# A change to a kernel

A Trainium2 kernel in raw Bass. Each change is traced through the code before it is run; then its result is given, and at the end why.

## The inputs

From the reference program:

~~~python
kernel_name = 'mk_perceiver_d1_seqx_r4_670a15'
~~~

The reference program's inputs, by name, type and shape:

~~~text
x: float32 [4, 256, 256]
ctx_1024: float32 [4, 4096, 256]
L0_xattn_w1_w: float32 [256, 256]
L0_xattn_w1_b: float32 [256]
L0_xattn_w2_w: float32 [256, 512]
L0_xattn_w2_b: float32 [256]
L0_attn_q_w: float32 [256, 256]
L0_attn_q_b: float32 [256]
L0_attn_k_w: float32 [256, 256]
L0_attn_k_b: float32 [256]
L0_attn_v_w: float32 [256, 256]
L0_attn_v_b: float32 [256]
L0_attn_o_w: float32 [256, 256]
L0_attn_o_b: float32 [256]
L0_ffn_gate_w: float32 [8, 256]
L0_ffn_wg: float32 [8, 1024, 256]
L0_ffn_wu: float32 [8, 1024, 256]
L0_ffn_wd: float32 [8, 256, 1024]
~~~

## The kernel

This version passes the check below. Parts that the changes do not touch are left out, as marked.

~~~python
import concourse.bass as bass
from concourse import mybir
from contextlib import ExitStack
F32 = mybir.dt.float32
F32R = mybir.dt.float32r
I32 = mybir.dt.int32
BF16 = mybir.dt.bfloat16
ALU = mybir.AluOpType
ACT = mybir.ActivationFunctionType
X_AXIS = mybir.AxisListType.X
P = 128
BATCH, NTOK, D = 4, 256, 256
# ... lines 13 to 17 left out
DC = D // P
KT = KEYS // P
BANK = 512
# ... lines 21 to 25 left out
HEADS, DH, WIN = 16, 16, 64
HPC = P // DH
KEY0 = [0, P - WIN]
STRIPS = 3
UNITS = [(t, hc) for t in range(2) for hc in range(DC)]
QUAD = 32
QUADS = P // QUAD
SIDES = 2
GROUPS = SIDES
WORK = [(b, u) for b in range(BATCH) for u in range(len(UNITS))]
LOOK = 3
GROUP0 = [GROUPS * n for n in range(len(WORK) + 1)]
E, INNER, TOPK = 8, 1024, 2
# ... lines 39 to 50 left out
KEPT = STRIPS * HEADS * QUAD
# ... lines 52 to 56 left out
ROWS_HEADS = [len(UNITS), 2 * len(UNITS), 3 * len(UNITS), len(WORK) - 2, len(WORK)]
# ... lines 58 to 61 left out
SETUP_AT, SETUP_BANK = CHUNKS - 3, [6, 7, 3, 3]
LATE_STATS, LATE_ROOT, LATE_NORM, LATE_TURN, LATE_COPY = 4, 10, [9, 11], 12, 14
FIRST_AT, SECOND_AT = [1, 2, 3, 5], [4, 6, 7, 8]
# ... lines 65 to 70 stand in the diff
PARTS = 3
FILL_AT = {0: (2, 0), 1: (2, 1), 2: (1, 2), 3: (1, 3), 5: (3, 0), 6: (3, 1), 7: (2, 2), 8: (2, 3), 9: (3, 2), 10: (3, 3)}
FILL_ORDER = [(0, 0), (0, 1), (0, 2), (0, 3), (1, 0), (1, 1)] + list(FILL_AT.values())
# ... lines 74 to 79 left out
def perceiver(nc, x, ctx, ctx_cols, first_weights, w2_b, second_weights, third_weights, o_b, up_weights, down_weights, out):
    stack = ExitStack()
    with stack:
        def sb(name, cols, dt=F32):
            return stack.enter_context(nc.sbuf_tensor(name, [P, cols], dt))
        def sem(name):
            return stack.enter_context(nc.semaphore(name))
# ... lines 87 to 90 left out
        region_w = sb("region_w", RAW * DC * BANK)
# ... lines 92 to 100 left out
        raw = [region_w[:, n * DC * BANK:(n + 1) * DC * BANK].rearrange("p (c n) -> p c n", c=DC) for n in range(RAW)]
        xn01 = [scores[s][:, (CHUNKS - 1) * BANK:].rearrange("p (t d) -> p t d", t=TPB) for s in range(2)]
        qT_f, k_side_f, v_wide_f, sl0, sl1, sl2, sl3 = cut(region_a, [DC * TOK, SIDES * DC * TOK, BATCH * KEPT] + [HPC * P] * 4)
        qT = qT_f.rearrange("p (c n) -> p c n", c=DC)
        k_side = k_side_f.rearrange("p (a c n) -> p a c n", a=SIDES, c=DC)
        local = [s.rearrange("p (h k) -> p h k", h=HPC) for s in (sl0, sl1, sl2, sl3)]
        _, pT_f, _, headsT_f = cut(region_s, [TILES * D, 4 * BANK, DC * TOK, DC * TOK])
        pT = pT_f.rearrange("p (r k n) -> p r k n", r=4, k=TPG)
        v_wide = v_wide_f.rearrange("p (t h n) -> p t h n", t=BATCH * STRIPS, h=HEADS)
        headsT = headsT_f.rearrange("p (c n) -> p c n", c=DC)
# ... lines 111 to 115 left out
        x3n = x3n_f.rearrange("p (t d) -> p t d", t=TILES)
        place_row = place_row_f.bitcast(BF16).rearrange("p (i r) -> p i r", i=PICKS)
# ... lines 118 to 123 stand in the diff
        xr_t = sb("residual", TILES * D)
        xr = xr_t[:, :].rearrange("p (t d) -> p t d", t=TILES)
# ... lines 126 to 131 left out
        wide_parts = two_parts("wide", (SPLIT + 1) * DC * BANK)
        turned_parts = two_parts("turned", 2 * BANK)
        ctxT_hi, ctxT_lo = [t[:, 0:SPLIT * DC * BANK].rearrange("p (r c n) -> p r c n", r=SPLIT, c=DC) for t in wide_parts]
        val_hi, val_lo = [t[:, 0:SPLIT * DC * BANK].rearrange("p (r k d) -> p r k d", r=VALS, k=PAIR) for t in wide_parts]
        late_rows = sb("late_rows", TPB * D)[:, :].rearrange("p (t d) -> p t d", t=TPB)
        xn = [*xn01, late_rows, late_rows]
        bf_hi, bf_lo = [t[:, SPLIT * DC * BANK:].rearrange("p (n c k) -> p n c k", n=2, c=DC) for t in wide_parts]
        pT_hi, pT_lo = [t[:, :].rearrange("p (r k n) -> p r k n", r=2, k=PAIR) for t in turned_parts]
        w_hi, w_lo = [t[:, 0:RING * DC * BANK].rearrange("p (r c n) -> p r c n", r=RING, c=DC) for t in wide_parts]
# ... lines 141 to 143 left out
        qwT, kwT, vwT, owT, gwT, qbc, kbc, vbc = cut(third_sb, [DC * D] * 4 + [DC * E] + [DC] * 3)
        qwT, kwT, vwT, owT, gwT = [part.rearrange("p (c n) -> p c n", c=DC) for part in (qwT, kwT, vwT, owT, gwT)]
        gate = sb("centred_gate", DC * E)[:, :].rearrange("p (c e) -> p c e", c=DC)
        even_share, gate_mean = sb("even_share", P), sb("gate_mean", E)
        ident = sb("ident", P)
# ... lines 149 to 158 left out
        head_rows = sb("head_rows", HPC)
# ... lines 160 to 162 left out
        obr = sb("ob_rows", D)
# ... lines 164 to 172 left out
        linv = sb("inv_sums", TPB)
        oT_t = sb("cross_outT", DC * NTOK)[:, :]
# ... lines 175 to 182 stand in the diff
        level = sb("level_with_top", TILES * E)[:, :].rearrange("p (t e) -> p t e", t=TILES)
        nth = sb("choices", TOPK * BLOCKS * E, BF16)[:, :].rearrange("p (n t e) -> p n t e", n=TOPK, t=BLOCKS)
# ... lines 185 to 206 left out
        psum = stack.enter_context(nc.psum_tensor("psum", [P, 8 * BANK], F32))
        bank = [psum[:, n * BANK:(n + 1) * BANK] for n in range(8)]
        mean_sum = bank[6][:, BANK - E:BANK]
# ... lines 210 to 212 left out
        first_loaded, b2_loaded, second_loaded, third_loaded = sem("first_loaded"), sem("b2_loaded"), sem("second_loaded"), sem("third_loaded")
        ob_loaded = sem("ob_loaded")
# ... lines 215 to 221 left out
        queries_high, queries_ready = sem("queries_high"), sem("queries_ready")
# ... lines 223 to 231 left out
        shifting, bias2_ready = sem("shifting"), sem("bias2_ready")
        rstd_ready, x2_turned, x2T_ready, biased = sem("rstd_ready"), sem("x2_turned"), sem("x2T_ready"), sem("biased")
# ... lines 234 to 240 stand in the diff
        p3_done, p3_act = sem("p3_done"), sem("p3_act")
        gate_centred, behind_scaled = sem("gate_centred"), sem("behind_scaled")
# ... lines 243 to 271 left out
        def seen_scores():
            return psum[:, 0:QUADS * BANK].rearrange("p (j n) -> p j n", j=QUADS)[:, :, 0:SIDES * P].rearrange(
                "p j (a k) -> p j a k", a=SIDES)
        def values_of(b, a, strips):
            return v_wide[:, b * STRIPS:(b + 1) * STRIPS][:, strips, a::SIDES, a * DH:(a + 1) * DH]
# ... lines 277 to 300 left out
        def over_keys(cols):
            return cols.rearrange("p (h a) -> p h a", a=1).broadcast_to([P, HPC, P])
# ... lines 303 to 305 left out
        def _(sp):
# ... lines 307 to 326 left out
            sp.dma_start(b2r[:, :], w2_b.rearrange("(a n) -> a n", a=1).broadcast_to([P, D])).then_inc(b2_loaded, 16)
# ... lines 328 to 335 left out
            sp.dma_start(third_sb, third_weights).then_inc(third_loaded, 16)
            sp.dma_start(obr[:, :], o_b.rearrange("(a n) -> a n", a=1).broadcast_to([P, D])).then_inc(ob_loaded, 16)
# ... lines 338 to 374 left out
            sp.wait_ge(local_done, len(WORK))
            load_up(0)
            sp.wait_ge(localpv_done, 2 * len(UNITS))
            load_up(1)
            sp.wait_ge(localpv_done, 3 * len(UNITS))
# ... lines 380 to 382 left out
            sp.wait_ge(localpv_done, len(WORK))
# ... lines 384 to 401 left out
        def _(pool):
# ... lines 403 to 406 left out
            nc.gpsimd.memset(ident[:, :], 0.0).then_inc(pool_step, 1)
# ... lines 408 to 450 left out
            nc.gpsimd.affine_select(out=head_rows[:, :], in_=head_rows[:, :], compare_op=ALU.is_ge, fill=0.0, base=0,
                                    pattern=[[-DH, HPC]], channel_multiplier=1).then_inc(pool_step, 1)
            pool.wait_ge(pool_step, 8)
            for t in range(TPB):
                nc.gpsimd.affine_select(out=mask[t][:, :], in_=mask[t][:, :], compare_op=ALU.is_ge, fill=MASKED, base=WIN - t * P + KEY0[t],
                                        pattern=[[1, P]], channel_multiplier=-1).then_inc(consts, 1)
            nc.gpsimd.affine_select(out=head_rows[:, :], in_=head_rows[:, :], compare_op=ALU.is_ge, fill=0.0, base=DH - 1,
                                    pattern=[[DH, HPC]], channel_multiplier=-1).then_inc(consts, 1)
            pool.wait_ge(consts, N_CONST)
            pool.wait_ge(first_consts, 3)
            nc.gpsimd.tensor_copy(mask[1][WIN:P, :], mask[0][WIN:P, :]).then_inc(pool_step, 1)
            pool.wait_ge(pool_step, 9)
            nc.gpsimd.tensor_copy(ident_b[:, :], ident[:, :]).then_inc(masks_ready, 1)
            for t in range(TPB):
                nc.gpsimd.tensor_copy(mask_b[t][:, :].rearrange("p (a k) -> p a k", a=SIDES),
                                      mask[t][:, :].rearrange("p (a k) -> p a k", a=1).broadcast_to([P, SIDES, P])).then_inc(masks_ready, 1)
            def root(rows, at, done):
                two = slice(2 * rows, 2 * rows + 2)
                pool.wait_ge(var_ready, at)
                nc.gpsimd.tensor_tensor(sd[:, two], mv[:, two, 1], eps_c[:, :].broadcast_to([P, 2]), ALU.add).then_inc(sd_ready, 1)
                pool.wait_ge(sd_ready, at)
                nc.gpsimd.tensor_tensor(rstd[:, two], sd[:, two], minus_half[:, :].broadcast_to([P, 2]), ALU.pow).then_inc(rstd_ready, 1)
                pool.wait_ge(rstd_ready, done)
            def root_second(b):
                two = slice(2 * b, 2 * b + 2)
                root(b, SECOND_AT[b], ROOT_SECOND[b])
                nc.gpsimd.tensor_tensor(shift[:, two], mv[:, two, 0], rstd[:, two], ALU.mult).then_inc(shifting, 1)
                pool.wait_ge(shifting, b + 1)
                nc.gpsimd.tensor_tensor(shift[:, two], zeros[:, 0:2], shift[:, two], ALU.subtract).then_inc(bias2_ready, 1)
# ... lines 480 to 486 stand in the diff
            def add_b2(b):
                part = xr[:, b * TPB:(b + 1) * TPB, :]
                pool.wait_ge(b2_loaded, 16)
                pool.wait_ge(xn_ready, FIRST_AT[b] * TPB)
                nc.gpsimd.tensor_tensor(part, part, b2r[:, :].rearrange("p (a d) -> p a d", a=1).broadcast_to([P, TPB, D]),
                                        ALU.add).then_inc(b2_added, 1)
# ... lines 493 to 520 left out
                        root(b + 2, FIRST_AT[b + 2], ROOT_FIRST[b + 2])
                    if b < 2 and g == PAIRS - 1:
                        add_b2(b + 2)
# ... lines 524 to 531 stand in the diff
                    pool.wait_ge(heads_ready, GATE_MEAN + 1)
                    nc.gpsimd.tensor_tensor(gate, gwT, gate_mean[:, :].rearrange("p (a e) -> p a e", a=1).broadcast_to([P, DC, E]),
                                            ALU.subtract).then_inc(gate_centred, 1)
                if n == LAST_BIAS:
                    rows_biased(BATCH - 1)
            pool.indirect_dma_start(out=xg[AHEAD - 1], out_offset=None, in_=up_weights.rearrange("e m p (a n) -> (e m p a) n", n=D),
                                    in_offset=bass.IndirectOffsetOnAxis(ap=spare_i[:, 0:1], axis=0)).then_inc(spare_gathered, 16)
            for s in range(2):
                pool.wait_ge(rstd3_ready, s + 1)
                for t in range(*LAST_ROWS[s]):
                    nc.gpsimd.tensor_scalar(x3n[:, t, :], xr[:, t, :], mv[:, t, 0:1], rstd[:, t:t + 1],
                                            ALU.subtract, ALU.mult).then_inc(x3_ready[s], 1)
            def gather_rows(j):
# ... lines 545 to 547 left out
                pool.indirect_dma_start(
                    out=xg[n], out_offset=None,
                    in_=x3_dram, in_offset=bass.IndirectOffsetOnAxis(ap=token[:, j:j + 1], axis=0)).then_inc(xg_loaded[n], 16)
            def store_results(j):
# ... lines 552 to 558 left out
                nc.gpsimd.tensor_tensor(pool_pause[:, 0:1], zeros[:, 0:1], zeros[:, 0:1], ALU.add).then_inc(paused, 1)
                pool.indirect_dma_start(
                    out=sum_dram, out_offset=bass.IndirectOffsetOnAxis(ap=token[:, j:j + 1], axis=0),
                    in_=yt[n], in_offset=None, compute_op=ALU.add).then_inc(y_stored[n], 16)
            pool.wait_ge(rstd3_ready, len(LAST_ROWS))
            pool.wait_ge(behind_ready, 1)
            nc.gpsimd.tensor_tensor(behind[:, :], behind[:, :], rstd[:, :], ALU.mult).then_inc(behind_scaled, 1)
# ... lines 566 to 578 left out
            for n in range(SLOT_TILES - ADDED):
                pool.indirect_dma_start(
                    out=back[n], out_offset=None,
                    in_=sum_dram, in_offset=bass.IndirectOffsetOnAxis(ap=token[:, ADDED + n:ADDED + n + 1], axis=0)).then_inc(rows_back[n], 16)
# ... lines 583 to 593 left out
        def _(act):
            def deviation(s):
                two = slice(2 * s, 2 * s + 2)
                act.wait_ge(var_ready, FIRST_AT[s])
                nc.scalar.activation(sd[:, two], mv[:, two, 1], ACT.Sqrt, bias=eps_c[:, :]).then_inc(sd_ready, 1)
            def copy(dst, src):
                return nc.scalar.activation(dst, src, ACT.Copy)
            def setup_copy(b):
                act.wait_ge(setup_turned, b + 1)
                copy(xnT[:, :, b * NTOK:(b + 1) * NTOK], bank[SETUP_BANK[b]].rearrange("p (c n) -> p c n", c=DC)).then_inc(setup_out, 1)
            def queries_high_part(b):
                act.wait_ge(queries_done, b + 1)
                for kc in range(DC):
                    nc.scalar.activation(bf_hi[:, b % 2, kc], bank[2 + kc][:, 0:NTOK], ACT.Identity,
                                         bias=b1c[:, kc:kc + 1]).then_inc(queries_high, 1)
# ... lines 609 to 614 left out
            def rows_normed(b):
                act.wait_ge(bias2_ready, b + 1)
                for t in range(TPB):
                    at = b * TPB + t
                    nc.scalar.activation(x2n[:, t, :], xr[:, at, :], ACT.Identity, bias=shift[:, at:at + 1], scale=rstd[:, at:at + 1]).then_inc(xn_ready, 1)
            def rows_turned(b):
                act.wait_ge(x2_turned, b + 1)
                copy(x2nT[:, :, b * NTOK:(b + 1) * NTOK], bank[7].rearrange("p (c n) -> p c n", c=DC)).then_inc(x2T_ready, 1)
            for i in range(BATCH // 2):
                for n in range(2):
                    b = i * 2 + n
                    def ctx_out(ch):
# ... lines 627 to 632 left out
                        copy(ctxT_hi[:, at % SPLIT], raw[at % RAW]).then_inc(ctxT_high, 1)
# ... lines 634 to 644 left out
                    def values_high(g):
                        value_room(act, b, g)
                        act.wait_ge(ctx_loaded[n][g // 4], (b // 2) * 16 + 16)
                        copy(val_hi[:, value_slot(b, g)], ctx_sb[n][:, g * PAIR:(g + 1) * PAIR, :]).then_inc(val_high_act, 1)
# ... lines 649 to 666 left out
                    for g in range(PAIRS):
                        act.wait_ge(probs_turned, b * PAIRS + g + 1 + FIRST)
                        act.wait_ge(pv_done, b * PAIRS + max(g - 1, 0) + FIRST)
                        copy(pT_hi[:, g % 2], probs_bank(g).rearrange("p (k n) -> p k n", k=PAIR)).then_inc(probsT_high, 1)
# ... lines 671 to 683 left out
            def project_out(b, f):
                act.wait_ge(proj_done, FILL_ORDER.index((b, f)) + 1)
                cols = slice(b * NTOK, (b + 1) * NTOK)
                for c in range(DC):
                    part = bank[7][:, c * NTOK:(c + 1) * NTOK]
                    if f == 0:
                        last = nc.scalar.activation(qT[:, c, cols], part, ACT.Identity, bias=qbc[:, c:c + 1])
                    elif f == 1:
                        for a in range(SIDES):
                            last = nc.scalar.activation(k_side[:, a, c, cols], part, ACT.Identity, bias=kb_side[a][:, c:c + 1],
                                                        scale=side[:, a:a + 1])
                    else:
                        act.wait_ge(zeroed, 2)
                        strips, width = ((slice(0, STRIPS, 2), BANK), (slice(1, 2), D))[f - 2]
                        last = copy(values_of(b, c, strips), values_from(bank[7][:, 0:width], c))
                last.then_inc(proj_out, 1)
            def local_softmax(n):
                b, u = WORK[n]
                act.wait_ge(less_max, n + 1)
                nc.scalar.activation(local[u], local[u], ACT.Exp, scale=float(DH) ** -0.5).then_inc(local_exp, 1)
            def local_evict(n):
                b, u = WORK[n]
                for g in range(GROUPS):
# ... lines 707 to 721 stand in the diff
                nc.scalar.activation(sd[:, part], mv[:, part, 1], ACT.Sqrt, bias=eps_c[:, :]).then_inc(sd3_ready, 1)
            def rows_turned3(s):
                t0, t1 = LAST_ROWS[s]
                act.wait_ge(p3_done, s + 1)
                copy(xrT[:, :, t0 * P:t1 * P], bank[ROWS_BANK[s]][:, 0:DC * (t1 - t0) * P].rearrange("p (c n) -> p c n", c=DC)).then_inc(p3_act, 1)
            def high(k):
# ... lines 728 to 730 left out
                copy(w_hi[:, k % RING], group_of(k)).then_inc(high_ready, 1)
            local_softmax(0)
            project_out(1, 0)
            local_softmax(1)
            project_out(1, 1)
            local_softmax(2)
            for n in range(len(WORK)):
                local_evict(n)
# ... lines 739 to 745 stand in the diff
                    high(0)
                    rows_turned3(0)
                if n + LOOK < len(WORK):
                    local_softmax(n + LOOK)
                if n + LOOK == len(WORK) - 1:
                    nc.scalar.activation(act_pause[:, 2:3], zeros[:, 0:1], ACT.Sqrt)
                if n == LAST_TURN:
                    rows_turned(BATCH - 1)
                if n in FILL_AT:
# ... lines 755 to 761 stand in the diff
            rows_turned3(2)
            act.wait_ge(bias3_ready, 1)
            nc.scalar.activation(x3n[:, 4, :], xr[:, 4, :], ACT.Identity, bias=shift[:, 4:5], scale=rstd[:, 4:5]).then_inc(x3_ready[2], 1)
# ... lines 765 to 767 left out
            nc.scalar.activation(x3n[:, 5, :], xr[:, 5, :], ACT.Identity, bias=shift[:, 5:6], scale=rstd[:, 5:6]).then_inc(x3_ready[2], 1)
            high(1)
            nc.scalar.activation(act_pause[:, 3:4], zeros[:, 0:1], ACT.Exp)
            def tile_step(j):
# ... lines 772 to 775 left out
                nc.scalar.activation(silu[n][:, 0:BANK], bank[0], ACT.Silu).then_inc(silu_ready, 1)
                act.wait_ge(g_done, j * 2 + 2)
                nc.scalar.activation(silu[n][:, BANK:INNER], bank[1], ACT.Silu).then_inc(silu_ready, 1)
# ... lines 779 to 786 left out
            def tile_hidT(j, n):
                for half in range(2):
                    act.wait_ge(hid_turned, j * 2 + half + 1)
                    copy(hidT[n][:, half * BANK:(half + 1) * BANK], bank[4 + half]).then_inc(hidT_ready, 1)
# ... lines 791 to 798 left out
        def _(dve):
# ... lines 800 to 811 left out
            def normalise(s, rows=None):
# ... lines 813 to 818 left out
                for t in rows or range(2 * s, 2 * s + 2):
                    nc.vector.tensor_scalar(xn[s][:, t - 2 * s, :], xr[:, t, :], mv[:, t, 0:1], rstd[:, t:t + 1],
                                            ALU.subtract, ALU.mult).then_inc(xn_ready, 1)
# ... lines 822 to 824 left out
            def key_sides():
                dve.wait_ge(third_loaded, 16)
                then(nc.vector.tensor_reduce(side[:, :], head_rows[:, :].rearrange("p (j a) -> p a j", a=SIDES), axis=X_AXIS, op=ALU.add))
                for a in range(SIDES):
                    for c in range(DC):
                        nc.vector.tensor_tensor(kb_side[a][:, c:c + 1], kbc[:, c:c + 1], side[:, a:a + 1], ALU.mult).then_inc(sides_ready, 1)
                dve.wait_ge(sides_ready, SIDES * DC)
            def first_queries():
                dve.wait_ge(proj_done, 1)
                for c in range(DC):
                    last = nc.vector.tensor_scalar(qT[:, c, 0:NTOK], bank[2][:, c * NTOK:(c + 1) * NTOK], qbc[:, c:c + 1], None, ALU.add)
                last.then_inc(proj_out, 1)
            def first_keys():
                dve.wait_ge(proj_done, 2)
                for a in range(SIDES):
                    for c in range(DC):
                        last = nc.vector.tensor_scalar(k_side[:, a, c, 0:NTOK], bank[3][:, c * NTOK:(c + 1) * NTOK], kbc[:, c:c + 1], side[:, a:a + 1],
                                                       ALU.add, ALU.mult)
# ... lines 843 to 850 left out
            def local_max(n):
                b, u = WORK[n]
                dve.wait_ge(local_done, n + 1)
# ... lines 854 to 868 stand in the diff
                    def ctx_low(b, ch):
                        at = b * CHUNKS + ch
# ... lines 871 to 881 left out
                    def outputs(b):
                        dve.wait_ge(fused_done, b + 1)
                        dve.wait_ge(b2_added, b + 1)
                        for t in range(TPB):
                            part = xr[:, b * TPB + t, :]
                            last = nc.vector.scalar_tensor_tensor(out=part, in0=bank[6 + t][:, 0:D], scalar=linv[:, t:t + 1], in1=part,
                                                                  op0=ALU.mult, op1=ALU.add)
                        last.then_inc(rest_added, 1)
                        dve.wait_ge(rest_added, b + 1)
                        for t in range(TPB):
                            part = xr[:, b * TPB + t, :]
                            last = nc.vector.tensor_tensor(part, part, bank[6 + t][:, D:2 * D], ALU.add)
# ... lines 894 to 897 left out
                    def queries_low(b):
                        for kc in range(DC):
                            dve.wait_ge(queries_high, b * DC + kc + 1)
                            last = nc.vector.scalar_tensor_tensor(out=bf_lo[:, b % 2, kc], in0=bank[2 + kc][:, 0:NTOK],
                                                                  scalar=b1c[:, kc:kc + 1], in1=bf_hi[:, b % 2, kc].bitcast(F32),
                                                                  op0=ALU.add, op1=ALU.subtract)
                        last.then_inc(queries_ready, 1)
# ... lines 905 to 909 left out
                    for ch in range(CHUNKS):
# ... lines 911 to 913 left out
                        if b == 0 and ch < ACT_EVICTS:
                            dve.wait_ge(scores_out, (ch + 1) * TPB + FIRST)
                            both = region_s[:, :].rearrange("p (t k) -> p t k", t=TPB)[:, :, ch * BANK:(ch + 1) * BANK]
                            then(nc.vector.tensor_reduce(cmax[:, :, ch], both, axis=X_AXIS, op=ALU.max))
                        for t in range(TPB if b > 0 or ch >= ACT_EVICTS else 0):
                            dve.wait_ge(scores_done, b * (CHUNKS * TPB) + (ch * TPB + t + 1) + FIRST)
                            nc.vector.tensor_scalar(scores[t][:, ch * BANK:(ch + 1) * BANK], score_bank(ch, t), float(D) ** -0.5, LOWEST, ALU.mult, ALU.max,
                                                    accum_out=cmax[:, t, ch:ch + 1]).then_inc(scores_out, 1)
                            if ch == CHUNKS - 1:
                                dve.wait_ge(scores_out, b * (CHUNKS * TPB) + ch * TPB + t + 1 + FIRST)
                                nc.vector.tensor_reduce(nmax[:, t:t + 1], cmax[:, t, :], axis=X_AXIS, op=ALU.max, negate=True).then_inc(max_ready, 1)
# ... lines 925 to 936 left out
                    for g in range(PAIRS):
# ... lines 938 to 943 left out
                            dve.wait_ge(x_loaded[b + 2], 16)
                            statistics(range((b + 2) * TPB, (b + 3) * TPB))
# ... lines 946 to 951 stand in the diff
                            first_queries()
                        if b == BATCH - 1 and g == 2:
# ... lines 954 to 961 left out
                    then(nc.vector.tensor_reduce(lsum[:, :], lpart, axis=X_AXIS, op=ALU.add))
                    then(nc.vector.reciprocal(linv[:, :], lsum[:, :]))
                    dve.wait_ge(pv_done, b * PAIRS + PAIRS + FIRST)
                    for c in range(DC):
                        last = nc.vector.tensor_copy(oT[:, c, :], bank[6 + c][:, 0:NTOK])
# ... lines 967 to 970 left out
            def output(s):
# ... lines 972 to 975 left out
                nc.vector.tensor_tensor(part, part, bank[ROWS_BANK[s]][:, 0:(t1 - t0) * D].rearrange("p (t d) -> p t d", t=t1 - t0),
                                        ALU.add).then_inc(heads_added, 1)
                dve.wait_ge(heads_added, s + 1)
                statistics(range(t0, t1))
            def inverse_root(s):
                part = slice(*LAST_ROWS[s])
                dve.wait_ge(sd3_ready, s + 1)
                nc.vector.reciprocal(rstd[:, part], sd[:, part]).then_inc(rstd3_ready, 1)
            def normalise_rows(s):
                inverse_root(s)
                dve.wait_ge(rstd3_ready, s + 1)
                for t in range(*LAST_ROWS[s]):
                    nc.vector.tensor_scalar(x3n[:, t, :], xr[:, t, :], mv[:, t, 0:1], rstd[:, t:t + 1],
                                            ALU.subtract, ALU.mult).then_inc(x3_ready[s], 1)
# ... lines 990 to 992 left out
            for n in range(len(WORK)):
                if n + 1 < len(WORK):
# ... lines 995 to 1000 stand in the diff
                dve.wait_ge(high_ready, k + 1)
                nc.vector.tensor_tensor(w_lo[:, k % RING], group_of(k), w_hi[:, k % RING].bitcast(F32), ALU.subtract).then_inc(low_ready, 1)
            output(0)
            output(1)
            inverse_root(0)
            output(2)
            inverse_root(1)
            output(3)
            low(0)
            inverse_root(2)
            dve.wait_ge(rstd3_ready, 3)
            part = slice(*LAST_ROWS[2])
            nc.vector.scalar_tensor_tensor(out=shift[:, part], in0=mv[:, part, 0], scalar=-1.0, in1=rstd[:, part],
                                           op0=ALU.mult, op1=ALU.mult).then_inc(bias3_ready, 1)
# ... lines 1015 to 1019 left out
            def over_e(col):
                return col[:, :].rearrange("p (t a) -> p t a", a=1).broadcast_to([P, TILES, E])
            ranked = priority[:, :].rearrange("p (a e) -> p a e", a=1).broadcast_to([P, TILES, E])
            for n in range(TOPK):
                left = (seen, less_top)[n]
                then(nc.vector.tensor_reduce(top[n][:, :], left, axis=X_AXIS, op=ALU.max))
                then(nc.vector.tensor_tensor(level, left, over_e(top[n]), ALU.is_equal))
                then(nc.vector.tensor_tensor(level, level, ranked, ALU.mult))
                then(nc.vector.tensor_reduce(winner[n][:, :], level, axis=X_AXIS, op=ALU.max))
                nc.vector.tensor_tensor(nth[:, n, 0:TILES, :], ranked, over_e(winner[n]), ALU.is_equal).then_inc(picks_ready, 1)
                dve.wait_ge(picks_ready, n + 1)
                if n == 0:
                    then(nc.vector.scalar_tensor_tensor(out=less_top, in0=nth[:, 0, 0:TILES, :], scalar=LOWEST, in1=seen, op0=ALU.mult, op1=ALU.add))
# ... lines 1033 to 1036 left out
            def over_t(cols):
                return cols.rearrange("p (a e) -> p a e", a=1).broadcast_to([P, TILES, E])
            then(nc.vector.tensor_tensor(started, counts.rearrange("p (e a) -> p e a", a=1).broadcast_to([P, E, E]),
                                         steps[:, :].rearrange("p (a k) -> p a k", a=1).broadcast_to([P, E, E]), ALU.is_gt))
            nc.vector.tensor_tensor(level, ranks, over_t(first_slot[:, :]), ALU.add)
            then(nc.vector.tensor_reduce(need[:, 0:E], started, axis=X_AXIS, op=ALU.add))
            then(nc.vector.tensor_tensor(weighed, need[:, :].rearrange("p (a f) -> p a f", a=1).broadcast_to([P, E, E + 1]), lower_i, ALU.mult))
            then(nc.vector.tensor_reduce(more_at[:, :], weighed, axis=X_AXIS, op=ALU.add))
            then(nc.vector.scalar_tensor_tensor(out=past_first, in0=ranks, scalar=float(P), in1=over_t(more_at[:, :]), op0=ALU.is_ge, op1=ALU.mult))
            then(nc.vector.tensor_tensor(level, level, past_first, ALU.add))
# ... lines 1047 to 1064 left out
            nc.vector.tensor_tensor(pairs(place_tile[:, :, 2], PICKS), is_tile, per_pick(tile_of_token, EVEN), ALU.mult).then_inc(tiles_placed, 1)
# ... lines 1066 to 1076 left out
            nc.vector.tensor_tensor(token[:, :], beside[:, :], found[:, 1], ALU.add).then_inc(tokens_ready, 1)
# ... lines 1078 to 1096 left out
            def tile_y(j, n):
# ... lines 1098 to 1102 left out
                if j < SLOT_TILES - 1:
                    nc.vector.tensor_scalar(yt[n], bank[6][:, 0:D], weight[:, j:j + 1], None, ALU.mult).then_inc(y_ready, 1)
                else:
                    dve.wait_ge(shared_added, 1)
                    nc.vector.scalar_tensor_tensor(out=yt[n], in0=bank[0][:, 0:D], scalar=weight[:, j:j + 1], in1=back[1],
                                                   op0=ALU.mult, op1=ALU.add).then_inc(y_ready, 1)
            tile_xgT(0, 0)
            dve.wait_ge(weights_found, 1)
            nc.vector.tensor_reduce(weight[:, :], bank[6][:, 0:PARTS * EVEN].rearrange("p (v j) -> p j v", v=PARTS)[:, 0:SLOT_TILES],
                                    axis=X_AXIS, op=ALU.add).then_inc(tokens_ready, 1)
            for j in range(SLOT_TILES):
# ... lines 1114 to 1127 left out
                if j == 2:
                    nc.vector.tensor_copy(before_last[:, :], token[:, ADDED:ADDED + 1])
                    nc.vector.tensor_copy(last_tokens, token[:, ADDED + 1:ADDED + 2].broadcast_to([P, P])).then_inc(tokens_wide, 1)
# ... lines 1131 to 1135 left out
                if j == 1:
                    then(nc.vector.tensor_tensor(begun, more_start, more_at[:, 1:E].rearrange("p (a e) -> p a e", a=1).broadcast_to([P, MORE, E - 1]),
                                                 ALU.is_ge))
                    with nc.allow_low_precision(reason="a count up to 7"):
                        nc.vector.tensor_reduce(owner[:, :], begun, axis=X_AXIS, op=ALU.add).then_inc(owner_ready, 1)
            dve.wait_ge(y_ready, ADDED + 1)
            dve.wait_ge(rows_back[0], 16)
            nc.vector.tensor_tensor(back[0], yt[ADDED % 2], back[0], ALU.add).then_inc(rows_added, 1)
            dve.wait_ge(rows_back[1], 16)
            dve.wait_ge(shared_done, 1)
            nc.vector.tensor_tensor(back[1], back[1], bank[7][:, 0:D], ALU.add).then_inc(shared_added, 1)
            tile_y(SLOT_TILES - 1, 0)
        @block.tensor
        def _(pe):
# ... lines 1150 to 1195 left out
            def local_score(n):
                b, u = WORK[n]
                t, hc = UNITS[u]
# ... lines 1199 to 1215 left out
            for i in range(BATCH // 2):
                for n in range(2):
                    b = i * 2 + n
                    def score(ch):
                        if ch == 0:
                            pe.wait_ge(queries_ready, b + 1)
# ... lines 1222 to 1250 left out
                    def turn_probs(g):
# ... lines 1252 to 1255 left out
                        for k in range(PAIR):
                            for t in range(TPB):
                                at = k * NTOK + t * P
                                last = turn(probs_bank(g)[:, at:at + P], scores[t][:, (g * PAIR + k) * P:(g * PAIR + k + 1) * P])
                        last.then_inc(probs_turned, 1)
                    def weigh(g):
                        pe.wait_ge((val_low_pool, val_low_dve)[g % 2], b * (PAIRS // 2) + g // 2 + 1)
                        pe.wait_ge(probsT_ready, b * PAIRS + g + 1 + FIRST)
                        for k in range(PAIR):
                            for c in range(DC):
                                for m, (v, p) in enumerate(((val_lo, pT_hi), (val_hi, pT_lo), (val_hi, pT_hi))):
                                    last = nc.tensor.matmul(bank[6 + c][:, 0:NTOK], v[:, value_slot(b, g), k, c * P:(c + 1) * P], p[:, g % 2, k, :],
# ... lines 1268 to 1279 left out
                    turn_probs(0)
                    turn_probs(1)
# ... lines 1282 to 1287 stand in the diff
                        project(0, 0, bank[2])
# ... lines 1289 to 1294 stand in the diff
                        if b == BATCH - 1 and g == 4:
                            pe.wait_ge(proj_out, 1)
# ... lines 1297 to 1307 left out
            def local_turn(n, g):
                b, u = WORK[n]
                at = GROUP0[n] + g
                if at > 1:
                    pe.wait_ge(localT_ready, at - 1)
                for k, h in blocks(u, g):
                    last = turn(bank[4 + at % 2][:, k * P:(k + 1) * P], local[u][:, h, :])
                last.then_inc(local_turned, 1)
            def local_weigh(n):
                b, u = WORK[n]
                t, hc = UNITS[u]
                if n > 0:
                    pe.wait_ge(heads_ready, n)
# ... lines 1321 to 1325 left out
                for strip, lo, hi in ([(0, 0, P)] if t == 0 else [(1, 0, WIN), (2, WIN, P)]):
                    for g in range(GROUPS):
                        at = GROUP0[n] + g
                        pe.wait_ge(localT_ready, at + 1)
# ... lines 1330 to 1336 stand in the diff
                    pe.wait_ge(proj_out, FILL_ORDER.index((b, f)))
                project(b, f, bank[7])
# ... lines 1339 to 1343 left out
            def output_rows(s):
                pe.wait_ge(heads_ready, ROWS_HEADS[s])
                if s == 0:
                    pe.wait_ge(proj_out, BATCH * len(FILLS))
                else:
                    pe.wait_ge(less_max, len(WORK))
                t0, t1 = LAST_ROWS[s]
                for t in range(t0, t1):
                    for c in range(DC):
                        last = nc.tensor.matmul(bank[ROWS_BANK[s]][:, (t - t0) * D:(t - t0 + 1) * D], headsT[:, c, t * P:(t + 1) * P],
                                                owT[:, c, :], start=c == 0, stop=c == DC - 1)
                last.then_inc(p2c_done, 1)
            def rows_turn3(s):
                t0, t1 = LAST_ROWS[s]
                pe.wait_ge(heads_added, s + 1)
                for c in range(DC):
                    for t in range(t0, t1):
# ... lines 1361 to 1373 stand in the diff
                if n > 0:
                    local_weigh(n - 1)
# ... lines 1376 to 1380 left out
                if n == len(WORK) - 5:
                    output_rows(0)
                if n == len(WORK) - 2:
# ... lines 1384 to 1386 left out
            local_weigh(len(WORK) - 1)
# ... lines 1388 to 1502 left out
def kernel(**inputs):
# ... lines 1504 to 1509 left out
    def bias(name):
# ... lines 1511 to 1536 left out
~~~

## The check

Each version is built for the chip and then run in the instruction-level simulator with its race detector on. The run must end, and the outputs must be finite and agree with the reference within bounds. A version can fail by a data race, a semaphore race, a deadlock, NaN or inf, wrong values, a read of memory that it has not written, or a refusal by the build. The simulator fills memory that was never written with NaN and refuses most reads of bytes that still belong to an earlier tile.

## Change 1, to the kernel above

~~~diff
--- before.py
+++ after.py
@@ -65,6 +65,7 @@
 ROOT_FIRST, ROOT_SECOND = [0, 1, 2, 4], [3, 5, 6, 7]
 ACT_EVICTS = CHUNKS - 1
 NORM_SECOND = 5
+V_BIAS = 8
 RAW, SPLIT, VALS = 6, 3, 6
 ON_POOL = [[], [2, 4, 6], [2, 4, 6], [2, 4, 6]]
 TURN_FREE = [14, 16, 12]
@@ -118,6 +119,10 @@
         xrT = xrT_f.rearrange("p (c n) -> p c n", c=DC)
         hid = [xrT_f[:, n * INNER:(n + 1) * INNER] for n in range(2)]
         *xg, hidT0, hidT1, yt0, yt1, silu0, silu1 = cut(region_w, [D] * AHEAD + [INNER] * 2 + [D] * 2 + [INNER] * 2)
+        half_sums = silu0[:, 0:BANK].rearrange("p (h k) -> p h k", h=HPC)
+        quarter_sums = [silu0[:, BANK + n * P * DC:BANK + (n + 1) * P * DC].rearrange("p (h k) -> p h k", h=HPC) for n in range(2)]
+        inv_wide = silu1[:, 0:P]
+        inv_rows = [silu1[:, (1 + n) * P:(2 + n) * P] for n in range(2)]
         hidT, yt, silu = [hidT0, hidT1], [yt0, yt1], [silu0, silu1]
         _, last_tokens, same = cut(region_w, [RAW * DC * BANK - 2 * P, P, P])
         before_last = sb("tokens_before_last", 1)
@@ -175,8 +180,8 @@
         oT = oT_t.rearrange("p (c n) -> p c n", c=DC)
         x2n = oT_t.rearrange("p (t d) -> p t d", t=TPB)
         x2nT = xnT
-        hmax, hsum, hinv = [sb(name, len(UNITS) * HPC)[:, :].rearrange("p (u h) -> p u h", u=len(UNITS))
-                            for name in ("head_max", "head_sum", "head_inv")]
+        hmax, hsum = [sb(name, len(UNITS) * HPC)[:, :].rearrange("p (u h) -> p u h", u=len(UNITS))
+                            for name in ("head_max", "head_sum")]
         pause, kb_side = sb("pause", 1), [sb(f"kb_side{a}", DC) for a in range(SIDES)]
         act_pause, pool_pause = sb("act_pause", 5), sb("pool_pause", PAIRS)
         less_top = sb("logits_below_top", TILES * E)[:, :].rearrange("p (t e) -> p t e", t=TILES)
@@ -234,7 +239,9 @@
         zeroed = sem("zeroed")
         masks_ready, sides_ready = sem("masks_ready"), sem("sides_ready")
         local_done, row_max, less_max, local_exp = sem("local_done"), sem("row_max"), sem("less_max"), sem("local_exp")
-        row_sum, inv_ready, normed = sem("row_sum"), sem("inv_ready"), sem("normed")
+        row_sum, inv_ready = sem("row_sum"), sem("inv_ready")
+        halved, quartered, inv_copied = sem("halved"), sem("quartered"), sem("inv_copied")
+        v_bias_done, row_bias_ready = sem("v_bias_done"), sem("row_bias_ready")
         local_turned, localT_ready, localpv_done = sem("local_turned"), sem("localT_ready"), sem("localpv_done")
         heads_ready = sem("heads_ready")
         p2c_done, heads_added, sd3_ready, rstd3_ready = sem("p2c_done"), sem("heads_added"), sem("sd3_ready"), sem("rstd3_ready")
@@ -480,7 +487,7 @@
             def rows_biased(b):
                 part = xr[:, b * TPB:(b + 1) * TPB, :]
                 if b == 0:
-                    pool.wait_ge(ob_loaded, 16)
+                    pool.wait_ge(row_bias_ready, 1)
                 pool.wait_ge(xn_ready, SECOND_AT[b] * TPB)
                 nc.gpsimd.tensor_tensor(part, part, obr[:, :].rearrange("p (a d) -> p a d", a=1).broadcast_to([P, TPB, D]),
                                         ALU.add).then_inc(biased, 1)
@@ -524,8 +531,14 @@
             pool.wait_ge(pv_done, BATCH * PAIRS + FIRST)
             nc.gpsimd.memset(v_wide_f[:, KEPT:], 0.0).then_inc(zeroed, 1)
             for n, (b, u) in enumerate(WORK):
-                pool.wait_ge(inv_ready, n + 1)
-                nc.gpsimd.tensor_tensor(local[u], local[u], over_keys(hinv[:, u, :]), ALU.mult).then_inc(normed, 1)
+                pool.wait_ge(local_exp, n + 1)
+                if n > 0:
+                    pool.wait_ge(quartered, n)
+                nc.gpsimd.tensor_tensor(half_sums, local[u][:, :, 0:WIN], local[u][:, :, WIN:P], ALU.add).then_inc(halved, 1)
+                pool.wait_ge(halved, n + 1)
+                if n > 1:
+                    pool.wait_ge(row_sum, n - 1)
+                nc.gpsimd.tensor_tensor(quarter_sums[n % 2], half_sums[:, :, 0:QUAD], half_sums[:, :, QUAD:WIN], ALU.add).then_inc(quartered, 1)
                 if n == LAST_ROOT:
                     root_second(BATCH - 1)
                 if n == GATE_CENTRED:
@@ -707,15 +720,12 @@
                     at = GROUP0[n] + g
                     act.wait_ge(local_turned, at + 1)
                     copy(pT[:, at % 4], bank[4 + at % 2].rearrange("p (k n) -> p k n", k=TPG)).then_inc(localT_ready, 1)
-            def local_out(n):
-                b, u = WORK[n]
-                t, hc = UNITS[u]
+            def local_inverse(n):
                 act.wait_ge(localpv_done, n + 1)
-                last = nc.scalar.activation(headsT[:, hc, b * NTOK + t * P:b * NTOK + (t + 1) * P], bank[6][:, 0:P], ACT.Identity,
-                                            bias=vbc[:, hc:hc + 1])
+                last = copy(inv_wide, bank[6][:, P:2 * P])
                 if n == GATE_MEAN:
                     last = copy(gate_mean[:, :], mean_sum)
-                last.then_inc(heads_ready, 1)
+                last.then_inc(inv_copied, 1)
             def root3(s):
                 part = slice(*LAST_ROWS[s])
                 act.wait_ge(var_ready, 2 * DUOS + s + 1)
@@ -739,7 +749,7 @@
                 if n == len(WORK) - 2:
                     root3(0)
                 if n > 0:
-                    local_out(n - 1)
+                    local_inverse(n - 1)
                 if n == len(WORK) - 2:
                     root3(1)
                     act.wait_ge(up_loaded[0], 16)
@@ -755,7 +765,7 @@
                     project_out(*FILL_AT[n])
                 if n == LAST_NORM:
                     rows_normed(BATCH - 1)
-            local_out(len(WORK) - 1)
+            local_inverse(len(WORK) - 1)
             root3(2)
             rows_turned3(1)
             root3(3)
@@ -854,15 +864,24 @@
                 nc.vector.tensor_reduce(hmax[:, u, :], seen_scores(), axis=X_AXIS, op=ALU.max).then_inc(row_max, 1)
                 if n >= len(UNITS):
                     dve.wait_ge(local_turned, GROUP0[n - len(UNITS) + 1])
+                    dve.wait_ge(halved, n - len(UNITS) + 1)
                 dve.wait_ge(row_max, n + 1)
                 nc.vector.tensor_tensor(by_quad(local[u]), seen_scores(), by_quad(over_keys(hmax[:, u, :])),
                                         ALU.subtract).then_inc(less_max, 1)
             def local_sum(n):
                 b, u = WORK[n]
-                dve.wait_ge(local_exp, n + 1)
-                nc.vector.tensor_reduce(hsum[:, u, :], local[u], axis=X_AXIS, op=ALU.add).then_inc(row_sum, 1)
+                dve.wait_ge(quartered, n + 1)
+                nc.vector.tensor_reduce(hsum[:, u, :], quarter_sums[n % 2], axis=X_AXIS, op=ALU.add).then_inc(row_sum, 1)
                 dve.wait_ge(row_sum, n + 1)
-                nc.vector.reciprocal(hinv[:, u, :], hsum[:, u, :]).then_inc(inv_ready, 1)
+                if n > 1:
+                    dve.wait_ge(localpv_done, n - 1)
+                nc.vector.reciprocal(inv_rows[n % 2].rearrange("p (h a) -> p h a", h=HPC),
+                                     hsum[:, u, :].rearrange("p (h a) -> p h a", a=1).broadcast_to([P, HPC, DH])).then_inc(inv_ready, 1)
+            def local_out(n):
+                b, u = WORK[n]
+                t, hc = UNITS[u]
+                dve.wait_ge(inv_copied, n + 1)
+                nc.vector.tensor_tensor(headsT[:, hc, b * NTOK + t * P:b * NTOK + (t + 1) * P], bank[6][:, 0:P], inv_wide, ALU.mult).then_inc(heads_ready, 1)
             for i in range(BATCH // 2):
                 for n in range(2):
                     b = i * 2 + n
@@ -946,6 +965,10 @@
                         if b < 2 and g in LATE_NORM:
                             at = (b + 2) * TPB + LATE_NORM.index(g)
                             normalise(b + 2, range(at, at + 1))
+                        if b == 0 and g == V_BIAS + 2:
+                            dve.wait_ge(v_bias_done, 1)
+                            dve.wait_ge(ob_loaded, 16)
+                            nc.vector.tensor_tensor(obr[:, :], obr[:, :], bank[2][:, 0:D], ALU.add).then_inc(row_bias_ready, 1)
                         if b == 2 and g == 10:
                             key_sides()
                         if b == BATCH - 1 and g == 1:
@@ -995,8 +1018,11 @@
                     local_sum(n + 1)
                 if n + LOOK < len(WORK):
                     local_max(n + LOOK)
+                if n > 0:
+                    local_out(n - 1)
                 if n == 0:
                     statistics(range(TILES - TPB, TILES))
+            local_out(len(WORK) - 1)
             def low(k):
                 dve.wait_ge(high_ready, k + 1)
                 nc.vector.tensor_tensor(w_lo[:, k % RING], group_of(k), w_hi[:, k % RING].bitcast(F32), ALU.subtract).then_inc(low_ready, 1)
@@ -1282,6 +1308,8 @@
                     pe.wait_ge(scores_out, (b + 1) * (TPB * CHUNKS) - TPB + FIRST)
                     if b + 1 < BATCH:
                         pe.wait_ge(setup_out, b + 2)
+                        if b == 1:
+                            pe.wait_ge(row_bias_ready, 1)
                         queries(b + 1)
                     else:
                         pe.wait_ge(third_loaded, 16)
@@ -1289,6 +1317,12 @@
                         project(0, 1, bank[3])
                     for g in range(PAIRS):
                         weigh(g)
+                        if b == 0 and g == V_BIAS:
+                            pe.wait_ge(third_loaded, 16)
+                            pe.wait_ge(queries_ready, 2)
+                            for c in range(DC):
+                                last = nc.tensor.matmul(bank[2][:, 0:D], vbc[:, c:c + 1].broadcast_to([P, P]), owT[:, c, :], start=c == 0, stop=c == DC - 1)
+                            last.then_inc(v_bias_done, 1)
                         if b < 2 and g == LATE_TURN:
                             pe.wait_ge(queries_ready, b + 2)
                             setup_turn(b + 2)
@@ -1330,7 +1364,8 @@
                         for k, h in blocks(u, g):
                             last = nc.tensor.matmul(bank[6][k * QUAD:(k + 1) * QUAD, lo:hi], v_wide[:, b * STRIPS + strip, hc * HPC + h, :],
                                                     pT[:, at % 4, k, lo:hi], start=g == 0, stop=g == GROUPS - 1)
-                last.then_inc(localpv_done, 1)
+                pe.wait_ge(inv_ready, n + 1)
+                nc.tensor.matmul(bank[6][:, P:2 * P], inv_rows[n % 2], ident[:, :], start=True, stop=True).then_inc(localpv_done, 1)
             def project_next(b, f):
                 pe.wait_ge(x2T_ready, b + 1)
                 if (b, f) != (1, 0):
@@ -1361,13 +1396,13 @@
                         last = turn(bank[ROWS_BANK[s]][:, (c * (t1 - t0) + t - t0) * P:(c * (t1 - t0) + t - t0 + 1) * P], xr[:, t, c * P:(c + 1) * P])
                 last.then_inc(p3_done, 1)
             for n in range(len(WORK)):
-                pe.wait_ge(normed, n + 1)
-                local_turn(n, 0)
-                local_turn(n, 1)
                 if n + LOOK < len(WORK):
                     if WORK[n + LOOK][1] == 0:
                         pe.wait_ge(proj_out, FILL_ORDER.index((WORK[n + LOOK][0], 1)) + 1)
                     local_score(n + LOOK)
+                pe.wait_ge(local_exp, n + 1)
+                local_turn(n, 0)
+                local_turn(n, 1)
                 if n == len(WORK) - LOOK:
                     output_rows(1)
                     output_rows(2)
~~~

### Trace

**Step 1. The hunks in order.**
- Constant `V_BIAS = 8`.
- Views `half_sums`, `quarter_sums`, `inv_wide` and `inv_rows`, inside `silu0`/`silu1` of `region_w`.
- `hinv` goes.
- `normed` goes; `halved`, `quartered`, `inv_copied`, `v_bias_done` and `row_bias_ready` come.
- GpSimd: `rows_biased(0)` waits `row_bias_ready`; the in-place normalisation of `local[u]` becomes two halving adds.
- ScalarE: `local_out` becomes `local_inverse` (bank 6 columns 128:256 to `inv_wide`), called where `local_out` was.
- VectorE: `local_max` gains a `halved` wait; `local_sum` reduces 32 columns and writes `inv_rows`; the new `local_out` writes `headsT`; `obr` gains bank 2; the main loop gains `local_out(n - 1)`, with `local_out(len(WORK) - 1)` after it.
- TensorE: a `row_bias_ready` wait, a bias matmul into bank 2, an inverse-transposing matmul into bank 6, and scores ahead of turns.

**Step 2. Do the views fit?** `half_sums` is 8 x 64 = 512 columns, `silu0[0:512]`. Each quarter is 8 x 32 = 256, at 512:768 and 768:1024, which fills `silu0`. `inv_wide` and `inv_rows` take `silu1[0:384]`. The sizes agree. `AHEAD` and some other users of `region_w` are left out.

**Step 3. Is the arithmetic the same?** `matmul(bank[6][:, P:2 * P], inv_rows[n % 2], ident)` computes `lhsT.T @ rhs`, so row h*16+d, column token holds 1/sum of that token and head. The heads in `bank[6][:, 0:P]` lie as `k * QUAD` plus side times 16, which is h*16+d if block h sits in quadrant h//2 (`blocks` is left out). Scaling after the weighing is equivalent. The value bias passes through softmax weights that sum to 1, so `ob + vb @ owT` in `obr` is equivalent; the broadcast `vbc` column gives every row that same vector. Values raise no objection.

**Step 4. Operands.** `local_out` on VectorE has one PSUM input and one SBUF input; the PSUM page of the Trainium skill allows at most one tensor input from PSUM. The GpSimd adds touch SBUF only. The `obr` add reads one PSUM operand. All are legal.

**Step 5. Slot reuse.** `quarter_sums[n % 2]` at n=2 overwrites unit 0's slot after `row_sum` >= 1; at n=15, after `row_sum` >= 14, which is unit 13. `inv_rows` at n=2 waits `localpv_done` >= 1, and that increment now sits on the matmul that reads the slot. `half_sums` is rewritten after `quartered` >= n. `local[u]` at n=4 is overwritten after `local_turned` >= 2 and `halved` >= 1, covering both readers of unit 0. These close.

**Step 6. Bank 6.** `local_weigh(n)` waits `heads_ready` >= n, now raised by VectorE after `inv_copied` >= n, so both readers of unit n-1 are done. `mean_sum` is columns 504:512, apart from 128:256. No collision is seen here.

**Step 7. Bias matmul in bank 2.** At b=0, g=8 TensorE waits `queries_ready` >= 2, so both query readers have left bank 2. VectorE takes the result at g=10, and `weigh(9)` does not need it. Where `queries_low(1)` stands and what precedes the third weight load on the sync queue are left out. `rows_biased(0)` follows the second normalisation of batch 0, after the VectorE add at b=0. Nothing printed breaks.

**Step 8. Middle trip, n=5, for a cycle.**
- TensorE: `local_score(8)`, turns of unit 5, `local_weigh(4)`, which needs `heads_ready` >= 4 (VectorE trip 4) and `inv_ready` >= 5 (VectorE trip 3).
- ScalarE: `local_evict(5)`, `local_inverse(4)`, `local_softmax(8)`, which needs `less_max` >= 9.
- VectorE: `local_sum(6)` needs `quartered` >= 7 and `localpv_done` >= 5; then `local_max(8)`; then `local_out(4)`, which needs `inv_copied` >= 5.

Each wait points to work already issued or earlier in the same trip. The middle trips advance.

**Step 9. Trip 14, the special lines.** `len(WORK)` is 16, so `n == len(WORK) - 2` is n=14. ScalarE there runs, in program order:

`if n == len(WORK) - 2: root3(0)`, then `if n > 0: local_inverse(n - 1)`, then `root3(1)`.

`root3(0)` begins `act.wait_ge(var_ready, 2 * DUOS + s + 1)`. Which statistics meet it? The setup rows and the second normalisations give eight duos in all: the highest entry of `SECOND_AT` is 8, the last being `statistics(range(TILES - TPB, TILES))` at n=0. `root3(0)` takes the square root of `mv` for `LAST_ROWS[0]` after the attention output has been added, and those statistics come from `output(0)`, whose last line is `statistics(range(t0, t1))`. `DUOS` itself is left out, but the +1, +2, +3 steps match `output(0)`, `output(1)`, and so on.

**Step 10. Where VectorE reaches `output(0)`.** It stands after the whole `for n in range(len(WORK))` loop and after the added `local_out(len(WORK) - 1)`. In trip 14 VectorE does `local_sum(15)` and then `local_out(13)`, whose first line is `dve.wait_ge(inv_copied, 14)`. The fourteenth increment of `inv_copied` is `local_inverse(13)`, which ScalarE issues at its trip 14, after `root3(0)`.

So ScalarE sits in `root3(0)` waiting for the ninth `var_ready`. VectorE must pass `local_out(13)`, `local_out(14)` and `local_out(15)` before giving it, and `local_out(13)` waits for ScalarE. Each instruction queue runs in order; a blocked wait lets nothing behind it go.

**Step 11. Was the cycle absent before?** Earlier, VectorE's loop waited only for scores, exponentials and turns, so after `local_sum(15)` in trip 14 it went on to `output(0)` without anything from ScalarE's trip 14. `output_rows(0)`, at TensorE's n=11, needs `heads_ready` >= 4 and supplies it. The added `local_out` calls on VectorE are what tie it to ScalarE's tail.

Could another increment release it? `inv_copied` has one producer, `local_inverse`. A different value of `DUOS` would not help: if 2 * DUOS were below 8, `root3(0)` would not wait for the rows it reads, and the passing version needs those rows.

**Step 12. Remaining places.** At trip 15 and in the tail, `local_out(15)` before `output(0)` also needs `local_inverse(15)`, which follows ScalarE's `root3(1)` and `rows_turned3(0)`; both depend on `output` calls. That is a second form of the same cycle. The GpSimd waits at `GATE_CENTRED` and `LAST_BIAS` also depend on other engines, but their constants are left out.

**Step 13. Weighing.** Memory ordering, operands and arithmetic close as far as printed. The cycle between `root3(0)` on ScalarE and `local_out(13)` on VectorE holds on every schedule, because both queues are in program order. The forecast is that the run stops at trip 14, before any output is written, as a deadlock.

Verdict before the run: it deadlocks (chance of passing: 4 in 100).

### Result

The version deadlocked.

~~~text
DeadlockException: Deadlock detected!
simulate(): machine quiescent with 32 timeline(s) still parked — deadlock:
  core 0 I-1138: parked on SemWait { wait: SyncWait { sync_type: semaphore, id: 186, ant_name: Some("rstd3_ready"), wait_mode: sem_ge_imm, wait_value: Some(1), wait_reg: None }, receive_overhead_ns: 35 }
  core 0 I-147: parked on SemWait { wait: SyncWait { sync_type: semaphore, id: 184, ant_name: Some("heads_added"), wait_mode: sem_ge_imm, wait_value: Some(2), wait_reg: None }, receive_overhead_ns: 0 }
  core 0 I-2047: parked on SemWait { wait: SyncWait { sync_type: semaphore, id: 127, ant_name: Some("var_ready"), wait_mode: sem_ge_imm, wait_value: Some(9), wait_reg: None }, receive_overhead_ns: 8 }
[cut]
~~~

## Trying a fix

Steps 9, 10 and 12 found it. I-2047, `var_ready` >= 9, is ScalarE's `root3(0)`; I-147's `heads_added` >= 2 and I-1138's `rstd3_ready` >= 1 await later `output`/`inverse_root` calls. The listing is cut. Outputs 0 to 2 must precede `local_out(13)`; moving ScalarE's calls would likely strand TensorE's `rows_turn3(0)`.

~~~diff
--- before.py
+++ after.py
@@ -1019,4 +1019,10 @@
                 if n + LOOK < len(WORK):
                     local_max(n + LOOK)
+                if n == len(WORK) - 2:
+                    output(0)
+                    output(1)
+                    inverse_root(0)
+                    output(2)
+                    inverse_root(1)
                 if n > 0:
                     local_out(n - 1)
@@ -1027,9 +1033,4 @@
                 dve.wait_ge(high_ready, k + 1)
                 nc.vector.tensor_tensor(w_lo[:, k % RING], group_of(k), w_hi[:, k % RING].bitcast(F32), ALU.subtract).then_inc(low_ready, 1)
-            output(0)
-            output(1)
-            inverse_root(0)
-            output(2)
-            inverse_root(1)
             output(3)
             low(0)
~~~

Outputs 0 to 2 need `heads_ready` of at most 12, which `local_out(11)` gives in trip 12. They then release both `root3` calls of trip 14, so `local_inverse(13)` to `local_inverse(15)` can follow. `output(3)` needs 14 units and stays behind the loop. No semaphore count changes. The risk is the left-out TensorE lines of trip 14, or a race in the tail that the deadlock hid. Chance of passing: 80 in 100.

The patched version passed the check.

The run confirms that the deadlock is gone and that the race detector found nothing behind it; the patched version was not run on a chip. The patch cures the fault and keeps the change. "Outputs 0 to 2 must precede `local_out(13)`" is too strong: only `output(0)` must, and `output(1)` must precede `local_out(14)`. `rows_turn3(0)`'s place was a guess at left-out lines.

## Why change 1 failed

ScalarE and VectorE each take their instructions in order: the PSUM page of the Trainium skill gives both strict FIFO queues. A wait therefore must not stand ahead of work that its own producer needs on the same queue. A chip would hang on the same cycle (not run). Before the change, VectorE's loop waited for nothing from ScalarE's trip 14, so `output(0)` was always reached.

The trace in hindsight. The forecast was right, by the right cause. Steps 9 and 10 decided it: ninth `var_ready` against fourteenth `inv_copied`, both recounted.

Step 11 is false in "waited only for scores, exponentials and turns": the loop also waited on VectorE's own `row_max` and `row_sum`. Its conclusion stands.

The message settles step 9's doubt: a parked value of 9 gives `DUOS` = 4. The cut listing does not show VectorE's wait on `inv_copied`; that half of the cycle rests on the printed code and on the patch that removed it. The second cycle in step 12, through `local_out(15)`, is real; the patched version does not have it, since `output(0)` and `output(1)` now come before that call.

Step 2 (`AHEAD`, other `region_w` users), step 3 (`blocks`), step 7 (`queries_low` placement) and step 12 (`GATE_CENTRED`, `LAST_BIAS`) rested on left-out lines; the patched version shows no failure there in simulation.

To carry over. When a change adds a wait between engines, list in program order what each engine of the chain waits for, in the middle trips, in the trips with special lines and in the tail. A wait may stand ahead of a producer that another engine needs, unless what it waits for lies, directly or through other engines, behind a wait for that same producer.
